# A change to a kernel

A Trainium2 kernel in raw Bass. Each change is traced through the code before it is run; then its result is given, and at the end why.

## The inputs

From the reference program:

~~~python
kernel_name = 'mk_adaln_d2_jaxref_r4_12a803'
~~~

The reference program's inputs, by name, type and shape:

~~~text
L0_attn_x: float32 [4, 1024, 256]
L0_attn_Wq: float32 [256, 256]
L0_attn_bq: float32 [256]
L0_attn_Wk: float32 [256, 256]
L0_attn_bk: float32 [256]
L0_attn_Wv: float32 [256, 256]
L0_attn_bv: float32 [256]
L0_attn_Wo: float32 [256, 256]
L0_attn_bo: float32 [256]
L0_ffn_Wg: float32 [256, 256]
L0_ffn_bg: float32 [256]
L0_ffn_We: float32 [8, 256, 256]
L0_ffn_be: float32 [8, 256]
L0_c: float32 [4, 256]
L0_wmod: float32 [256, 1536]
L1_attn_W_qkv: float32 [256, 3072]
L1_attn_b_qkv: float32 [3072]
L1_attn_W_out: float32 [1024, 256]
L1_attn_b_out: float32 [256]
L1_ffn_ln1_w: float32 [256]
L1_ffn_c_attn_w: float32 [256, 768]
L1_ffn_c_proj_w: float32 [256, 256]
L1_ffn_ln2_w: float32 [256]
L1_ffn_router_w: float32 [256, 8]
L1_ffn_w1: float32 [256, 4096]
L1_ffn_w2: float32 [4096, 256]
L1_c: float32 [4, 256]
L1_wmod: float32 [256, 1536]
~~~

## The kernel

This version passes the check below. Parts that the changes do not touch are left out, as marked.

~~~python
from contextlib import ExitStack
import concourse.bass as bass
from concourse import mybir
F32 = mybir.dt.float32
BF16 = mybir.dt.bfloat16
U32 = mybir.dt.uint32
ALU = mybir.AluOpType
ACT = mybir.ActivationFunctionType
AX = mybir.AxisListType.X
P = 128
B = 4
N = 1024
D = 256
NT = N // P
KC = D // P
EPS = 1e-5
TOPK = 32
E = 8
F = 512
FC = F // P
NEG_REPLACED = -3.0e38
class Attn:
    def __init__(self, name, slot, head, topk, bias, mask):
        self.name, self.slot, self.topk, self.bias = name, slot, topk, bias
        self.hg = P // slot
        self.groups = 16 // self.hg
        self.scale = float(head) ** -0.5
        self.mask = mask
        self.narrow = head == 16
        self.units = NT * self.hg
        self.pairs = self.units // 2
        self.order = (0, 2, 4, 6, 7, 5, 3, 1) if topk or slot == 64 else tuple(range(NT))
        self.chunks = [(i // 4 + 1) for i in self.order for _ in range(self.hg)]
        self.chunk_at = [sum(self.chunks[:u]) for u in range(self.units + 1)]
    def unit(self, u):
        return self.order[u // self.hg], u % self.hg
    def unit_of(self, i, j):
        return self.order.index(i) * self.hg + j
    def seconds(self, u):
        return sum(c == 2 for c in self.chunks[:u])
    def units_before(self, u, back, first):
        n = u - back + 1
        return max(n, 0) if first else n
    def chunks_before(self, u, back, first):
        n = self.units_before(u, back, first)
        return self.chunk_at[n] if n >= 0 else self.chunk_at[n + self.units] - self.chunk_at[-1]
    def each_group(self, eng, b, group, tail):
        with eng.Fori(0, 1) as g:
            group(g, b * self.groups + g, True)
        with eng.Fori(1, self.groups) as g:
            group(g, b * self.groups + g, False)
        tail(self.groups - 1, b * self.groups + (self.groups - 1))
A0 = Attn("a0", 32, 16, True, True, 0)
A1 = Attn("a1", 64, 64, False, True, 1)
A2 = Attn("a2", 32, 16, False, False, 0)
LNS = ["n0", "n1", "n2", "n3", "n4", "n5"]
class Chain:
    def __init__(self, eng, sem):
        self.eng, self.sem, self.n = eng, sem, 0
    def mark(self, ins):
        ins.then_inc(self.sem, 1)
        self.n += 1
        return self.n
    def need(self, n):
        self.eng.wait_ge(self.sem, n)
    def restart(self):
        self.eng.wait_ge(self.sem, self.n)
        self.eng.sem_clear(self.sem)
        self.n = 0
def build(nc, x, ct, wmod, wqkv, bqk, bv, wo, bo, ffn_wg, ffn_bg, ffn_we, ffn_be, ln_w, router_w, w1, w2, out):
    ctx = ExitStack()
    with ctx:
        def sb(name, shape, dt=F32):
            return ctx.enter_context(nc.sbuf_tensor(name, shape, dt))
        def ps(name, shape, dt=F32):
            return ctx.enter_context(nc.psum_tensor(name, shape, dt))
        def sem(name):
            return ctx.enter_context(nc.semaphore(name))
        mod_dram = nc.dram_tensor("mod_rows", (B, 2, 6, D), F32, kind="Internal").ap()
        pA = [ps(f"pA{i}", [P, N]) for i in range(2)]
        pT = [ps(f"pT{i}", [P, 512]) for i in range(2)]
        pO = ps("pO", [P, N])
        ident = sb("ident", [P, P])
        identm = sb("identm", [P, P], BF16)
        tri = sb("tri", [P, 2, P], BF16)
        iota8 = sb("iota8", [P, E])
        mhalf = sb("mhalf", [P, NT])
# ... lines 88 to 95 left out
        X = sb("X", [P, NT, D])
        Z = sb("Z", [P, NT, D])
# ... lines 98 to 107 left out
        bv_bc = sb("bv_bc", [P, P])
# ... lines 109 to 121 left out
        oall_w = stack[:, 1, :, :].rearrange("p h n -> p (h n)").bitcast(F32).rearrange("p (g n) -> p g n", g=8)
        ssb = sb("ssb", [P, 4, N])
        work = sb("work", [P, 2, N])
        pr = sb("pr", [P, 4, N])
        prT = sb("prT", [P, 4, N])
        keep = sb("keep", [P, 2, N], BF16)
# ... lines 128 to 131 left out
        vals = sb("vals", [P, 4, TOPK])
        nmax = sb("nmax", [P, 4])
        rsum = sb("rsum", [P, 32])
        rinv = sb("rinv", [P, 32])
# ... lines 136 to 151 left out
        H = [pr[:, 2 * i:2 * i + 2, :].rearrange("p a (f n) -> p (a f) n", n=512) for i in range(2)]
# ... lines 153 to 184 left out
        only = {"narrow": ("wn", "pn", "fn", "hn", "rn", "st", "vn", "vw", "vg"), "wide": ("w", "eqk", "ev"),
                "topk": ("cp", "th", "k", "p", "rs"), "plain": (), "bias": ("bs",)}
        at = {}
        for a in (A0, A1, A2):
            without = only["wide" if a.narrow else "narrow"] + (() if a.topk else only["topk"])\
                + (() if a.bias else only["bias"])
            at[a.name] = {k: sem(f"{a.name}_{k}") for k in (
# ... lines 192 to 223 left out
                "x",
            ) if k not in without}
        f0 = {k: sem(f"f0_{k}") for k in (
            "w",
# ... lines 228 to 250 left out
        N_WLD = 16 * 9
        TERMS = ((0, 0), (0, 1), (1, 0), (0, 2), (2, 0), (1, 1))
        KROWS = 16 * len(TERMS)
# ... lines 254 to 256 left out
        def _(sp):
# ... lines 258 to 277 left out
            def group_weights(a, g):
                s = at[a.name]
                sp.dma_start(wq, gw_d[a.name][bass.ds(g, 1)].rearrange("a p k n -> (a p) k n"))\
                  .then_inc(s["w"], 16)
                if a.bias:
                    sp.dma_start(bqk_sb[:, :], bqk[1][bass.ds(g, 1)].rearrange("a p n -> (a p) n"))\
                      .then_inc(s["w"], 16)
                    sp.dma_start(bv_bc[:, :], bv[1][bass.ds(g, 1)].partition_broadcast(P)
                                 .rearrange("p a n -> p (a n)")).then_inc(s["w"], 16)
            with sp.Fori(0, B) as b:
                sp.wait_ge(s_out, b * 16)
                sp.dma_start(X[:, :, :], x[bass.ds(b, 1)].rearrange("a (t p) d -> p (a t) d", p=P))\
                  .then_inc(s_bld, 16)
                sp.dma_start(fmr[0:24, :], mod_dram[bass.ds(b, 1)]
                             .rearrange("a l j (c p) -> (a l j c) p", p=P)).then_inc(s_bld, 16)
                for i, (l, j) in enumerate(((0, 2), (0, 5), (1, 2), (1, 3), (1, 4), (1, 5))):
                    sp.dma_start(bc[:, i, :], mod_dram[bass.ds(b, 1), l, j, :].partition_broadcast(P)
                                 .rearrange("p a n -> p (a n)")).then_inc(s_bld, 16)
                prev = None
                for n, a in enumerate((A0, A1, A2)):
                    if prev is not None:
                        sp.wait_ge(at[prev.name]["y"], b * NT + NT)
                    sp.dma_start(wo_sb[:, 0:a.groups, :], wo[n]).then_inc(at[a.name]["wo"], 16)
                    if a.narrow:
                        s = at[a.name]
                        sp.dma_start(wqn, wqkv[n]).then_inc(s["wn"], 16)
                        for c in range(KC):
                            for part_no in range(3):
                                if part_no < 2:
                                    sp.wait_ge(s["hn"], b * 8 + 4 * c + 2 * part_no + 2)
                                else:
                                    sp.wait_ge(s["rn"], b * 8 + 4 * c + 4)
                                for side in range(2):
                                    q = 2 * c + side
                                    src = lowp[:, q, :] if part_no == 2 else part[:, 2 * q + part_no, :]
                                    for t, term in enumerate(TERMS):
                                        if term[side] == part_no:
                                            sp.dma_start(stack[16 * t:16 * t + 16, side, 8 * c:8 * c + 8, :],
                                                         src).then_inc(s["st"], 16)
                    else:
                        group_weights(a, 0)
                        with sp.Fori(0, a.groups - 1) as g:
                            sp.wait_ge(at[a.name]["s"], (b * a.groups + g) * a.units + 1)
                            group_weights(a, g + 1)
                    if a is A0:
                        sp.wait_ge(at["a0"]["y"], b * NT + NT)
                        sp.dma_start(we, ffn_we).then_inc(f0["w"], 16)
                    prev = a
                sp.wait_ge(at["a2"]["y"], b * NT + NT)
                def expert(par, e):
                    sp.dma_start(w1_sb[par], w1[bass.ds(e, 1)].rearrange("a p k n -> (a p) k n"))\
                      .then_inc(m1["w%d" % par], 16)
                    sp.dma_start(w2_sb[par], w2[bass.ds(e, 1)].rearrange("a p k n -> (a p) k n"))\
                      .then_inc(m1["w%d" % par], 16)
                expert(0, 0)
                with sp.Fori(0, E // 2 - 1) as ep:
                    it = b * (E // 2) + ep
                    sp.wait_ge(m1["y"], it * 2 * NT)
                    expert(1, ep * 2 + 1)
                    sp.wait_ge(m1["y"], it * 2 * NT + NT)
                    expert(0, ep * 2 + 2)
                sp.wait_ge(m1["y"], (b * (E // 2) + E // 2 - 1) * 2 * NT)
                expert(1, E - 1)
                sp.wait_ge(s_fin, b + 1)
                sp.dma_start(out[bass.ds(b, 1)].rearrange("a (t p) d -> p (a t) d", p=P), X[:, :, :])\
                  .then_inc(s_out, 16)
            sp.wait_ge(s_out, B * 16)
        @block.gpsimd
        def _(pool):
            c = Chain(pool, s_const)
            c.mark(pool.memset(ident[:, :], 0.0))
            c.mark(pool.memset(identm[:, :], 0.0))
            c.mark(pool.memset(tri[:, :, :], 0.0))
            c.mark(pool.memset(mhalf[:, :], -0.5))
            c.mark(pool.memset(fmr[:, :], 0.0))
            c.mark(pool.memset(ones2[:, :], 1.0))
            c.mark(pool.iota(iota8[:, :], pattern=[[1, E]], base=0, channel_multiplier=0,
                             allow_small_or_imprecise_dtypes=True))
            c.need(c.n)
            c.mark(pool.affine_select(out=ident[:, :], in_=ident[:, :], compare_op=ALU.not_equal, fill=1.0,
                                      base=0, pattern=[[-1, P]], channel_multiplier=1))
            c.mark(pool.affine_select(out=identm[:, :], in_=identm[:, :], compare_op=ALU.not_equal, fill=80.0,
                                      base=0, pattern=[[-1, P]], channel_multiplier=1))
            for m, value in ((0, -(2.0 ** 90)), (1, -125.0)):
                c.mark(pool.affine_select(out=tri[:, m, :], in_=tri[:, m, :], compare_op=ALU.is_ge, fill=value,
                                          base=0, pattern=[[-1, P]], channel_multiplier=1))
            def norm(n, b):
                for h in range(2):
                    pool.wait_ge(ln[n]["var"], b * 2 + h + 1)
                    pool.tensor_tensor(rstd[:, 4 * h:4 * h + 4], ve[:, 4 * h:4 * h + 4], mhalf[:, 0:4], ALU.pow)\
                        .then_inc(ln[n]["rs"], 1)
            def narrow(a, b):
                s = at[a.name]
                U = a.units
                steps = 1 + (a.pairs if a.topk else 0)
                def group(g, it, first):
                    carried = [0]
                    def carrier():
                        pool.wait_ge(s["vw"], it * steps + carried[0])
                        pool.tensor_tensor(thr[:, :], ones2[:, :], ones2[:, :], ALU.mult).then_inc(s["vw"], 1)
                        carried[0] += 1
                    def values():
                        pool.wait_ge(s["vn"], b * 4 + 4)
                        pool.wait_ge(s["pv"], it * a.pairs)
                        carrier()
                        pool.tensor_copy(vs[:, :, :], vall[:, bass.ds(g, 1), :, :].rearrange("p a t d -> p (a t) d"))\
                            .then_inc(s["vg"], 1)
                    def select(p):
# ... lines 386 to 390 left out
                        for u in us:
                            pool.tensor_scalar(keep[:, u % 2, 0:w], ssb[:, u % 4, 0:w],
                                               vals[:, u % 4, TOPK - 1:TOPK], None, ALU.is_ge)\
                                .then_inc(s["k"], 1)
                        for u in us:
                            pool.wait_ge(s["k"], it * U + u + 1)
                            pool.wait_ge(s["e"], it * U + u + 1)
                            pool.tensor_tensor(pr[:, u % 4, 0:w], keep[:, u % 2, 0:w], pr[:, u % 4, 0:w],
                                               ALU.mult).then_inc(s["p"], 1)
                    if not a.topk:
                        values()
                        return
# ... lines 403 to 407 left out
            with pool.Fori(0, B) as b:
                norm("n0", b)
                narrow(A0, b)
                norm("n1", b)
                pool.memset(qm, 0.0).then_inc(s_qz, 1)
                for n in LNS[2:5]:
                    norm(n, b)
                narrow(A2, b)
                norm("n5", b)
        N_CONST = 11
        @block.scalar
        def _(act):
            chain = Chain(act, ac)
            act.wait_ge(s_mld, 48)
            act.activation(csig[:, :, :, :], ctile[:, :, :, :], ACT.Exp, scale=-1.0).then_inc(s_cexp, 1)
            act.wait_ge(s_wld, N_WLD)
            def norm(n, b, scale, shift):
                s = ln[n]
                for idx in range(4):
                    half, c = idx // 2, idx % 2
                    act.wait_ge(s["tr"], b * 4 + idx + 1)
                    act.activation(hT[:, c, half * 512:half * 512 + 512], pT[idx % 2][:, :], ACT.Identity,
                                   scale=scale[:, c:c + 1],
                                   bias=shift[:, c:c + 1] if shift is not None else 0.0).then_inc(s["ev"], 1)
            def project_narrow(a, b):
                s = at[a.name]
                if a.bias:
                    act.mul(bq_n[:, :], bqk_n[:, 0, :], a.scale).then_inc(s["bs"], 1)
                    act.wait_ge(s["bs"], b + 1)
                for c in range(KC):
                    for x in range(2):
                        q = 2 * c + x
                        act.wait_ge(s["pn"], b * 4 + q + 1)
                        bias = (bq_n if x == 0 else bqk_n[:, 1, :])[:, c:c + 1] if a.bias else 0.0
                        act.activation(full[:, q, :], pA[x][:, :], ACT.Identity, scale=a.scale if x == 0 else 1.0,
                                       bias=bias).then_inc(s["fn"], 1)
                    for x in range(2):
                        q = 2 * c + x
                        act.wait_ge(s["fn"], b * 4 + q + 1)
                        act.activation(part[:, 4 * c + 2 * x, :], full[:, q, :], ACT.Copy).then_inc(s["hn"], 1)
                    for x in range(2):
                        q = 2 * c + x
                        act.wait_ge(s["rn"], b * 8 + 4 * c + x + 1)
                        act.activation(part[:, 4 * c + 2 * x + 1, :], full[:, q, :], ACT.Copy).then_inc(s["hn"], 1)
            def attention(a, b):
                s = at[a.name]
                U, CH = a.units, a.chunk_at[-1]
                nw = 48 if a.bias else 16
                if a.narrow:
                    project_narrow(a, b)
                def row_sum(u, it, first):
                    w = (a.unit(u)[0] + 1) * P
                    act.wait_ge(s["p"], it * U + u + 1)
                    act.wait_ge(s["rs"], it * U + a.units_before(u, 2, first))
                    act.activation(junk[:, u % 2, 0:w], pr[:, u % 4, 0:w], ACT.Copy,
                                   accum_out=rsum[:, u:u + 1]).then_inc(s["rs"], 1)
                def out_of_psum(u, it, c0, first):
                    i, j = a.unit(u)
                    for c in range(c0, a.chunks[u]):
                        q = a.chunk_at[u] + c
                        w = min(i + 1 - 4 * c, 4) * P
                        act.wait_ge(s["t"], it * CH + q + 1)
                        act.wait_ge(s["pv"], it * a.pairs + (max(u // 2 - 1, 0) if first else u // 2 - 1))
                        act.activation(prT[:, u % 4, c * 512:c * 512 + w], pT[q % 2][:, 0:w], ACT.Copy)\
                           .then_inc(s["te"] if c == 0 else s["te2"], 1)
                def inverse(it):
                    act.wait_ge(s["bc"], it + 1)
                    act.wait_ge(s["o"], it)
                    for h in range(2):
                        act.activation(rbc[:, h * 512:h * 512 + 512], pT[h][:, :], ACT.Copy).then_inc(s["be"], 1)
                def group(g, it, first):
                    if not a.narrow:
                        act.wait_ge(s["w"], it * nw + nw)
                        act.mul(bq_s[:, :], bqk_sb[:, 0:1], a.scale).then_inc(s["bs"], 1)
                        act.wait_ge(s["bs"], it + 1)
                        act.wait_ge(s_qz, b + 1)
                        act.wait_ge(s["pj"], it * 3 + 1)
                        for j in range(a.hg):
                            sl = slice(j * a.slot, (j + 1) * a.slot)
                            act.activation(qm[sl, j, :], pA[0][sl, :], ACT.Identity, scale=a.scale,
                                           bias=bq_s[sl, :]).then_inc(s["eqk"], 1)
                        act.wait_ge(s["pj"], it * 3 + 2)
                        act.activation(kT, pA[1][:, :], ACT.Identity, bias=bqk_sb[:, 1:2])\
                           .then_inc(s["eqk"], 1)
                        if not first:
                            inverse(it - 1)
                    def copy(u):
                        w = (a.unit(u)[0] + 1) * P
                        act.wait_ge(s["s"], it * U + u + 1)
                        act.wait_ge(s["p"], it * U + a.units_before(u, 4, first))
                        act.activation(ssb[:, u % 4, 0:w], pA[u % 2][:, 0:w], ACT.Copy).then_inc(s["cp"], 1)
                    def exp_topk(u):
                        w = (a.unit(u)[0] + 1) * P
                        act.wait_ge(s["mx"], it * a.pairs + u // 2 + 1)
                        act.wait_ge(s["rs"], it * U + a.units_before(u, 4, first))
                        act.wait_ge(s["t"], it * CH + a.chunks_before(u, 4, first))
                        act.activation(pr[:, u % 4, 0:w], ssb[:, u % 4, 0:w], ACT.Exp,
                                       bias=nmax[:, u % 4:u % 4 + 1]).then_inc(s["e"], 1)
                    def exp_plain(u):
                        w = (a.unit(u)[0] + 1) * P
                        if u == 0:
                            act.wait_ge(s["ri"], it)
                        act.wait_ge(s["s"], it * U + u + 1)
                        act.wait_ge(s["mx"], it * U + u + 1)
                        act.wait_ge(s["t"], it * CH + a.chunks_before(u, 4, first))
                        act.activation(pr[:, u % 4, 0:w], pA[u % 2][:, 0:w], ACT.Exp,
                                       bias=nmax[:, u % 4:u % 4 + 1],
                                       accum_out=rsum[:, u:u + 1]).then_inc(s["e"], 1)
                    if a.topk:
                        copy(0)
                        copy(1)
                        for p in range(a.pairs):
                            for u in (2 * p, 2 * p + 1):
                                exp_topk(u)
                            for u in (2 * p + 2, 2 * p + 3):
                                if u < U:
                                    copy(u)
                            if p == 0 and not first:
                                end(it - 1)
                            if p == 1 and not first:
                                act.wait_ge(s["ri"], it)
                            if p >= 1:
                                for u in (2 * p - 2, 2 * p - 1):
                                    row_sum(u, it, first)
                                if p == 1 and not first:
                                    inverse(it - 1)
                                for u in (2 * p - 2, 2 * p - 1):
                                    out_of_psum(u, it, 0, first)
                    else:
                        for u in range(U):
                            exp_plain(u)
                            if a.narrow and u == 1 and not first:
                                inverse(it - 1)
                            if u >= 1:
                                out_of_psum(u - 1, it, 1, first)
                        out_of_psum(U - 1, it, 1, first)
                def end(it):
                    for u in (U - 2, U - 1):
                        row_sum(u, it, False)
                    for u in (U - 2, U - 1):
                        out_of_psum(u, it, 0, False)
                def tail(g, it):
                    if a.topk:
                        end(it)
                    inverse(it)
                a.each_group(act, b, group, tail)
            with act.Fori(0, B) as b:
                act.wait_ge(s_fmt, b + 1)
                act.activation(fm[:, :, :, :].rearrange("p l j c -> p (l j c)"), pT[0][:, 0:24], ACT.Copy)\
                   .then_inc(s_fm, 1)
                act.wait_ge(s_fm, b + 1)
# ... lines 559 to 562 left out
                for t in range(NT):
                    act.activation(lg[:, t, :], lg[:, t, :], ACT.Exp, bias=gsm[:, t, 0:1],
                                   accum_out=gsm[:, t, 1:2]).then_inc(f0["se"], 1)
                norm("n2", b, fm[:, 1, 1, :], fm[:, 1, 0, :])
# ... lines 567 to 570 left out
                act.wait_ge(m1["df"], b + 1)
                act.activation(gsm[:, :, 1], gsm[:, :, 0], ACT.Exp).then_inc(m1["e1"], 1)
                with act.Fori(0, E // 2) as ep:
                    it = b * (E // 2) + ep
                    for par in range(2):
                        for half in range(2):
                            for f in range(FC):
                                q = (par * 2 + half) * FC + f
                                act.wait_ge(m1["h"], it * 4 * FC + q + 1)
                                act.wait_ge(m1["y"], it * 2 * NT + max((par * 2 + half - 1) * 4, 0))
                                act.activation(H[half][:, f, :], pA[q // 2 % 2][:, q % 2 * 512:q % 2 * 512 + 512],
                                               ACT.Gelu).then_inc(m1["ge"], 1)
        @block.tensor
        def _(pe):
            pe.wait_ge(s_const, N_CONST)
            pe.wait_ge(s_csil, 1)
            for l in range(2):
                if l:
                    pe.wait_ge(s_mrow, 1)
                for c in range(3):
                    for k in range(KC):
                        mm = pe.matmul(pA[c // 2][0:B, c % 2 * 512:c % 2 * 512 + 512], csig[:, l, k, :],
                                       wm_sb[l][:, k, c * 512:c * 512 + 512], start=(k == 0), stop=(k == KC - 1))
                mm.then_inc(s_mmm, 1)
            pe.wait_ge(s_wld, N_WLD)
            def norm(n, b):
                s = ln[n]
                for idx in range(4):
                    half, c = idx // 2, idx % 2
                    if c == 0:
                        pe.wait_ge(s["xn"], b * NT + 4 * half + 4)
                    if idx >= 2:
                        pe.wait_ge(s["ev"], b * 4 + idx - 1)
                    for t in range(4):
                        mm = pe.transpose(pT[idx % 2][:, t * P:t * P + P],
                                          xn[:, 4 * half + t, c * P:c * P + P], ident[:, :])
                    mm.then_inc(s["tr"], 1)
            def project_narrow(a, b, n):
                s = at[a.name]
                pe.wait_ge(ln[n]["ev"], b * 4 + 4)
                pe.wait_ge(s["wn"], b * 16 + 16)
                for c in range(KC):
                    for x in range(2):
                        if c:
                            pe.wait_ge(s["fn"], b * 4 + x + 1)
                        for h in range(2):
                            for k in range(KC):
                                mm = pe.matmul(pA[x][:, h * 512:h * 512 + 512],
                                               wqn[:, k, x * D + c * P:x * D + c * P + P],
                                               hT[:, k, h * 512:h * 512 + 512],
# ... lines 621 to 623 left out
                for t in range(NT):
                    if t >= 4:
                        pe.wait_ge(s["vn"], b * 4 + t // 2 - 1)
                    for k in range(KC):
                        mm = pe.matmul(pA[t // 2 % 2][:, t % 2 * 512:t % 2 * 512 + 512], hT[:, k, t * P:t * P + P],
                                       wqn[:, k, 2 * D:2 * D + 4 * P], start=(k == 0), stop=(k == KC - 1))
                    mm.then_inc(s["pj"], 1)
            def attention(a, b, n):
                s = at[a.name]
                U, CH = a.units, a.chunk_at[-1]
                nw = 48 if a.bias else 16
                done = s["cp"] if a.topk else s["e"]
                U2 = a.seconds(U)
                def free(q, it):
                    if q < 0:
                        pe.wait_ge(s["te"], it * U)
                        pe.wait_ge(s["te2"], it * U2)
                        pe.wait_ge(s["o"], it)
                        return
                    u = next(u for u in range(U) if a.chunk_at[u + 1] > q)
                    if q == a.chunk_at[u]:
                        pe.wait_ge(s["te"], it * U + u + 1)
                    else:
                        pe.wait_ge(s["te2"], it * U2 + a.seconds(u + 1))
                def turn(u, it):
                    i, j = a.unit(u)
                    pe.wait_ge(s["p"] if a.topk else s["e"], it * U + u + 1)
                    for c in range(a.chunks[u]):
                        q = a.chunk_at[u] + c
                        free(q - 2, it)
                        for kb in range(4 * c, min(4 * c + 4, i + 1)):
                            mm = pe.transpose(pT[q % 2][:, kb % 4 * P:kb % 4 * P + P],
                                              pr[:, u % 4, kb * P:kb * P + P], ident[:, :])
                        mm.then_inc(s["t"], 1)
                def values(p, it, halves=(0, 1)):
# ... lines 659 to 663 left out
                    if p == 0:
                        pe.wait_ge(s["o"], it)
                        if a.narrow:
                            pe.wait_ge(s["vg"], it + 1)
                    for kb in range(0 if 0 in halves else mid, i + 1 if 1 in halves else mid):
# ... lines 669 to 676 left out
                def broadcast(it):
                    pe.wait_ge(s["te"], it * U + U)
                    pe.wait_ge(s["te2"], it * U2 + U2)
                    pe.wait_ge(s["ri"], it + 1)
                    for i in range(NT):
                        for j in range(a.hg):
                            sl = slice(j * a.slot, (j + 1) * a.slot)
                            u = a.unit_of(i, j)
                            mm = pe.matmul(pT[i // 4][sl, i % 4 * P:i % 4 * P + P],
                                           rinv[:, u:u + 1].to_broadcast([P, a.slot]), ident[:, :],
                                           start=True, stop=True)
                    mm.then_inc(s["bc"], 1)
                def tail_turns(it):
                    if a.topk:
                        turn(U - 2, it)
                        turn(U - 1, it)
                        values(a.pairs - 2, it)
                def tail_end(it):
                    values(a.pairs - 1, it)
                    broadcast(it)
                def group(g, it, first):
                    if first and a.narrow:
                        pe.wait_ge(s["vn"], b * 4 + 4)
                        pe.wait_ge(s["st"], (b + 1) * 16 * 2 * KC * len(TERMS))
                    elif first:
                        pe.wait_ge(ln[n]["ev"], b * 4 + 4)
                    if not a.narrow:
                        pe.wait_ge(done, it * U)
                        pe.wait_ge(s["w"], it * nw + nw)
                        for w in range(2):
                            for h in range(2):
                                for k in range(KC):
                                    mm = pe.matmul(pA[w][:, h * 512:h * 512 + 512], wq[:, k, w * P:w * P + P],
                                                   hT[:, k, h * 512:h * 512 + 512],
                                                   start=(k == 0), stop=(k == KC - 1))
                            mm.then_inc(s["pj"], 1)
                        if not first:
                            tail_turns(it - 1)
                            tail_end(it - 1)
                        pe.wait_ge(s["eqk"], it * (a.hg + 1) + a.hg)
                        for t in range(NT):
                            for k in range(KC):
                                mm = pe.matmul(pA[0][:, t * P:t * P + P], hT[:, k, t * P:t * P + P],
                                               wq[:, k, 2 * P:3 * P], start=(k == 0), stop=(k == KC - 1))
                        mm.then_inc(s["pj"], 1)
                        pe.wait_ge(s["eqk"], it * (a.hg + 1) + a.hg + 1)
                        pe.wait_ge(s["ev"], it + 1)
                    def scores(u):
                        i, j = a.unit(u)
                        pe.wait_ge(done, it * U + a.units_before(u, 2, first or not a.narrow))
                        w = (i + 1) * P
                        for lo in range(0, w, 512):
                            hi = min(lo + 512, w)
                            if a.narrow:
                                h = g * a.hg + j
                                q = stack[0:KROWS, 0, bass.ds(h, 1), i * P:i * P + P].rearrange("p a n -> p (a n)")
                                k = stack[0:KROWS, 1, bass.ds(h, 1), lo:hi].rearrange("p a n -> p (a n)")
                            else:
                                q, k = qm[:, j, i * P:i * P + P], kT[:, lo:hi]
                            mm = pe.matmul(pA[u % 2][:, lo:hi], q, k, start=True, stop=(hi < w))
                        mm = pe.matmul(pA[u % 2][:, w - P:w], identm[:, :], tri[:, a.mask, :],
                                       start=False, stop=True)
                        mm.then_inc(s["s"], 1)
                    for u in range(2):
                        scores(u)
                    if a.narrow and not a.topk and not first:
                        tail_turns(it - 1)
                        tail_end(it - 1)
                    for p in range(a.pairs):
                        for u in (2 * p, 2 * p + 1):
                            if u + 2 < U:
                                scores(u + 2)
                            if not a.topk:
                                turn(u, it)
                                if p:
                                    values(p - 1, it, (u % 2,))
                        if a.topk:
                            if p == 0 and not first:
                                tail_turns(it - 1)
                            if p == 1 and not first:
                                tail_end(it - 1)
                            if p >= 1:
                                turn(2 * p - 2, it)
                                turn(2 * p - 1, it)
                            if p >= 2:
                                values(p - 2, it)
                def tail(g, it):
                    tail_turns(it)
                    tail_end(it)
                if a.narrow:
                    project_narrow(a, b, n)
                a.each_group(pe, b, group, tail)
                pe.wait_ge(s["o"], b * a.groups + a.groups)
                pe.wait_ge(s["wo"], b * 16 + 16)
                pe.wait_ge(s["te"], (b * a.groups + a.groups) * U)
                pe.wait_ge(s["te2"], (b * a.groups + a.groups) * a.seconds(U))
                oall = oall_n if a.narrow else oall_w
                for t in range(NT):
                    if t >= 2:
                        pe.wait_ge(s["x"], b * NT + t - 1)
                    for g in range(a.groups):
                        mm = pe.matmul(pT[t % 2][:, 0:D], oall[:, g, t * P:t * P + P], wo_sb[:, g, :],
                                       start=(g == 0), stop=(g == a.groups - 1))
                    mm.then_inc(s["y"], 1)
            with pe.Fori(0, B) as b:
# ... lines 782 to 786 left out
                norm("n1", b)
                pe.wait_ge(ln["n1"]["ev"], b * 4 + 4)
                for t in range(NT):
                    if t >= 2:
# ... lines 791 to 796 left out
                def experts(t):
                    for half in range(2):
                        if t >= 1:
                            pe.wait_ge(f0["yc"], b * 2 * NT + 2 * t + half - 1)
                        for e2 in range(2):
                            e = 4 * half + 2 * e2
                            for k in range(KC):
                                mm = pe.matmul(pA[half][:, e2 * 512:e2 * 512 + 512], hT[:, k, t * P:t * P + P],
                                               we[:, k, e:e + 2, :], start=(k == 0), stop=(k == KC - 1))
                        mm.then_inc(f0["y"], 1)
# ... lines 807 to 812 left out
                for t in range(NT):
                    if t >= 2:
                        pe.wait_ge(f0["x"], b * NT + t - 1)
                    pe.matmul(pT[t % 2][:, 0:D], gT[:, t * P:t * P + P], be[:, :], start=True, stop=True)\
                      .then_inc(f0["yb"], 1)
                    if t:
# ... lines 819 to 823 left out
                norm("n5", b)
                pe.wait_ge(ln["n5"]["ev"], b * 4 + 4)
                for t in range(NT):
                    for k in range(KC):
# ... lines 828 to 830 left out
                with pe.Fori(0, E // 2) as ep:
                    it = b * (E // 2) + ep
                    def hidden(r):
# ... lines 834 to 836 left out
                        for f in range(FC):
                            q = r * FC + f
                            pe.wait_ge(m1["ge"], it * 4 * FC + max(q - 3, 0))
                            for k in range(KC):
                                mm = pe.matmul(pA[q // 2 % 2][:, q % 2 * 512:q % 2 * 512 + 512],
                                               w1_sb[par][:, k, f * P:f * P + P],
                                               hT[:, k, half * 512:half * 512 + 512],
                                               start=(k == 0), stop=(k == KC - 1))
                            mm.then_inc(m1["h"], 1)
                    def down(r):
                        par, half = r // 2, r % 2
                        if r == 0:
                            pe.wait_ge(m1["df"], b + 1)
                        pe.wait_ge(m1["ge"], it * 4 * FC + (r + 1) * FC)
                        for t in range(4):
                            q = r * 4 + t
                            pe.wait_ge(m1["z"], it * 2 * NT + max(q - 1, 0))
                            for f in range(FC):
                                mm = pe.matmul(pT[q % 2][:, 0:D], H[half][:, f, t * P:t * P + P],
                                               w2_sb[par][:, f, :], start=(f == 0), stop=(f == FC - 1))
                            mm.then_inc(m1["y"], 1)
# ... lines 858 to 863 left out
        def _(v):
# ... lines 865 to 896 left out
            def stats(t, src):
                ch.need(ch.mark(v.bn_stats(st[:, t, :], src[:, t, :])))
                ch.mark(v.bn_aggr(mv[:, t, :], st[:, t, :]))
            def variance(n, h):
                ch.need(ch.n)
                v.tensor_scalar(ve[:, 4 * h:4 * h + 4], mv[:, 4 * h:4 * h + 4, 1], EPS, None, ALU.add)\
                 .then_inc(ln[n]["var"], 1)
            def normal(n, b, src, h):
                v.wait_ge(ln[n]["rs"], b * 2 + h + 1)
                for t in range(4 * h, 4 * h + 4):
                    v.tensor_scalar(xn[:, t, :], src[:, t, :], mv[:, t, 0:1], rstd[:, t:t + 1],
                                    ALU.subtract, ALU.mult).then_inc(ln[n]["xn"], 1)
            def norm(n, b, src):
                for h in range(2):
                    at0 = ch.n
                    for t in range(4):
                        ch.mark(v.bn_stats(st[:, 4 * h + t, :], src[:, 4 * h + t, :]))
                    for t in range(4):
                        ch.need(at0 + t + 1)
                        ch.mark(v.bn_aggr(mv[:, 4 * h + t, :], st[:, 4 * h + t, :]))
                    variance(n, h)
                for h in range(2):
                    normal(n, b, src, h)
            def norm_on_the_way(n, t, added, b, src):
                if t:
                    v.wait_ge(added, b * NT + t)
                    stats(t - 1, src)
                    if t == 4:
                        variance(n, 0)
            def norm_end(n, added, b, src):
                normal(n, b, src, 0)
                v.wait_ge(added, b * NT + NT)
                stats(NT - 1, src)
                variance(n, 1)
                normal(n, b, src, 1)
            def attention(a, b):
                s = at[a.name]
                U, CH = a.units, a.chunk_at[-1]
                nw = 48 if a.bias else 16
                if a.narrow:
                    for c in range(KC):
                        for x in range(2):
# ... lines 939 to 947 left out
                    for t2 in range(4):
                        v.wait_ge(s["pj"], b * NT + 2 * t2 + 2)
                        psv = pA[t2 % 2][:, :].rearrange("p (t g d) -> p g t d", t=2, d=P)
                        if a.bias:
                            v.tensor_tensor(vall[:, :, 2 * t2:2 * t2 + 2, :], psv,
# ... lines 953 to 957 left out
                ch.restart()
                oall = oall_n if a.narrow else oall_w
                def inverse(it):
                    v.wait_ge(s["rs"] if a.topk else s["e"], it * U + U)
                    v.reciprocal(rinv[:, 0:U], rsum[:, 0:U]).then_inc(s["ri"], 1)
                def normalise(g, it):
                    v.wait_ge(s["pv"], it * a.pairs + a.pairs)
                    v.wait_ge(s["be"], it * 2 + 2)
                    v.tensor_tensor(oall[:, bass.ds(g, 1), :].rearrange("p a n -> p (a n)"), pO[:, :], rbc[:, :],
                                    ALU.mult).then_inc(s["o"], 1)
                def tail(g, it):
                    inverse(it)
                    normalise(g, it)
                def group(g, it, first):
                    def select(p):
# ... lines 973 to 976 left out
                        if p:
                            ch.need(ch.n)
                        v.wait_ge(s["k"], it * U + a.units_before(us[0], 3, first))
                        v.wait_ge(s["cp"], it * U + us[0] + 2)
                        ch.mark(v.memset(step[:, :], 0.0))
                        for u in us:
                            last[u] = ch.mark(v.max(vals[:, u % 4, 0:8], ssb[:, u % 4, 0:w]))
                        ch.need(last[us[1]])
                        v.wait_ge(s["e"], it * U + a.units_before(us[0], 3, first))
                        c = us[0] % 4
                        v.tensor_scalar(nmax[:, c:c + 2], vals[:, c:c + 2, 0], -1.0, None, ALU.mult)\
                         .then_inc(s["mx"], 1)
                        for r in range(TOPK // 8 - 1):
                            for u in us:
                                ch.need(last[u])
                                src = ssb[:, u % 4, 0:w] if r == 0 else work[:, u % 2, 0:w]
                                last[u] = ch.mark(v.match_replace(
                                    out=work[:, u % 2, 0:w], in_to_replace=vals[:, u % 4, 8 * r:8 * r + 8],
                                    in_values=src, imm_value=NEG_REPLACED))
                            for u in us:
                                ch.need(last[u])
                                m = v.max(vals[:, u % 4, 8 * r + 8:8 * r + 16], work[:, u % 2, 0:w])
                                if r < TOPK // 8 - 2:
                                    last[u] = ch.mark(m)
                                else:
                                    m.then_inc(s["th"], 1)
                    def rowmax(u):
                        w = (a.unit(u)[0] + 1) * P
                        v.wait_ge(s["s"], it * U + u + 1)
                        v.wait_ge(s["e"], it * U + a.units_before(u, 4, first))
                        v.tensor_reduce(nmax[:, u % 4:u % 4 + 1], pA[u % 2][:, 0:w], AX, ALU.max,
                                        negate=True).then_inc(s["mx"], 1)
                    def out_of_psum(u):
                        w = min(a.unit(u)[0] + 1, 4) * P
                        q = a.chunk_at[u]
                        v.wait_ge(s["t"], it * CH + q + 1)
                        v.wait_ge(s["pv"], it * a.pairs + (max(u // 2 - 1, 0) if first else u // 2 - 1))
                        v.tensor_copy(prT[:, u % 4, 0:w], pT[q % 2][:, 0:w]).then_inc(s["te"], 1)
                    if a.topk:
                        for p in range(a.pairs):
                            select(p)
                            if p == 1 and not first:
                                inverse(it - 1)
                            if p == 2 and not first:
                                normalise(g - 1, it - 1)
                        ch.restart()
                        return
                    if not a.narrow:
                        if not first:
                            tail(g - 1, it - 1)
                        v.wait_ge(s["w"], it * nw + nw)
                        v.wait_ge(s["pj"], it * 3 + 3)
                        psv = pA[0][:, :].rearrange("p (t n) -> p t n", n=P)
                        v.tensor_tensor(vs[:, :, :], psv, bv_bc[:, :].unsqueeze(1).to_broadcast([P, NT, P]),
                                        ALU.add).then_inc(s["ev"], 1)
                    rowmax(0)
                    if a.narrow and not first:
                        inverse(it - 1)
                    rowmax(1)
                    if a.narrow and not first:
                        normalise(g - 1, it - 1)
                    for u in range(U):
# ... lines 1039 to 1042 left out
            def project(a, b, dst, bias, gate_row, n_next):
                s = at[a.name]
                for t in range(NT):
                    norm_on_the_way(n_next, t, s["x"], b, dst)
                    v.wait_ge(s["y"], b * NT + t + 1)
                    y = pT[t % 2][:, 0:D]
                    if bias is not None:
                        n = ch.mark(v.tensor_tensor(tmp[t % 2], y, bias, ALU.add))
                        ch.need(n)
# ... lines 1052 to 1056 left out
            with v.Fori(0, B) as b:
# ... lines 1058 to 1067 left out
                for t in range(NT):
                    ch.mark(v.max(v8[:, t, :], lg[:, t, :]))
                for t in range(NT):
                    ch.need(second + t + 1)
# ... lines 1072 to 1089 left out
                for t in range(NT):
                    norm_on_the_way("n2", t, f0["x"], b, X)
                    made = [0, 0]
                    for e in range(E):
                        c = e % 2
                        src = pA[e // 4][:, e % 4 * D:e % 4 * D + D]
                        if e % 4 == 0:
                            v.wait_ge(f0["y"], b * 2 * NT + 2 * t + e // 4 + 1)
# ... lines 1098 to 1163 left out
                with v.Fori(0, E // 2) as ep:
                    it = b * (E // 2) + ep
                    for q in range(2 * NT):
                        par, t = q // NT, q % NT
                        v.wait_ge(m1["y"], it * 2 * NT + q + 1)
                        v.wait_ge(m1["z"], it * 2 * NT + max(q - NT + 1, 0))
                        v.scalar_tensor_tensor(out=Z[:, t, :], in0=pT[q % 2][:, 0:D],
                                               scalar=gate[:, t, bass.ds(ep * 2 + par, 1)], in1=Z[:, t, :],
# ... lines 1172 to 1181 left out
_INS = ["x", "ct", "wmod0", "wmod1", "wqkv0", "wqkv1", "wqkv2", "bqk0", "bqk1", "bv0", "bv1", "wo0", "wo1", "wo2",
        "bo0", "bo1", "ffn_wg", "ffn_bg", "ffn_we", "ffn_be", "ln_w", "router_w", "w1", "w2"]
def kernel(**inp):
# ... lines 1185 to 1187 left out
    def slots(w, slot):
        w = np.asarray(w)
        d = w.shape[-1] // 16
        w = w.reshape(w.shape[:-1] + (16, d))
        if d < slot:
            pad = np.zeros(w.shape[:-1] + (slot - d,), w.dtype)
            w = np.concatenate([w, pad], axis=-1)
        return w.reshape(w.shape[:-2] + (16 * slot // P, P))
    def group(wq, wk, wv, slot):
        ws = [slots(w, slot).reshape(KC, P, -1, P).transpose(2, 1, 0, 3) for w in (wq, wk, wv)]
        return np.ascontiguousarray(np.concatenate(ws, axis=3))
    def spread(w):
        w = np.asarray(w)
        return w.reshape(w.shape[:-1] + (KC, 8, 16)).swapaxes(-1, -2).reshape(w.shape)
    def narrow(wq, wk, wv):
        wq, wk = spread(wq), spread(wk)
        w = np.concatenate([wq, wk, slots(wv, 32).reshape(D, 4 * P)], axis=1)
        return np.ascontiguousarray(w.reshape(KC, P, N).transpose(1, 0, 2))
    def out_weights(w, slot):
        return np.ascontiguousarray(slots(np.asarray(w).T, slot).transpose(2, 1, 0))
# ... lines 1208 to 1236 left out
    for name in _INS:
        arrays[f"in_{name}"] = np.ascontiguousarray(arr[name])
        ap[name] = nc.dram_tensor(f"in_{name}", arr[name].shape, F32, kind="ExternalInput").ap()
    out = nc.dram_tensor("out_0", (B, N, D), F32, kind="ExternalOutput").ap()
# ... lines 1241 to 1247 left out
~~~

## The check

Each version is built for the chip and then run in the instruction-level simulator with its race detector on. The run must end, and the outputs must be finite and agree with the reference within bounds. A version can fail by a data race, a semaphore race, a deadlock, NaN or inf, wrong values, a read of memory that it has not written, or a refusal by the build. The simulator fills memory that was never written with NaN and refuses most reads of bytes that still belong to an earlier tile. The race detector takes semaphore waits and drains, with what follows from them, as order. Queue order serves between TensorE's matmuls and transposes, except in the row-tile case below; on another engine it does not order a compute instruction's write after an earlier compute instruction's read, whatever the distance. It also counts as data races, when nothing orders them, two engines on one PSUM bank and 32-partition quadrant, reads included; two matmuls from different row tiles of one tiling mode into one bank and quadrant; and two Pool instructions in which different Q7 cores both read or both write the same 16 partitions, the cores being counted from each operand's start partition. A wait on an engine's compute instruction covers its earlier compute instructions. Most reads of SBUF or PSUM bytes last written under another tensor's name are refused, padding included.

## Change 1, to the kernel above

~~~diff
--- before.py
+++ after.py
@@ -29,6 +29,7 @@
         self.narrow = head == 16
         self.units = NT * self.hg
         self.pairs = self.units // 2
+        self.even = 0 if self.narrow else 1
         self.order = (0, 2, 4, 6, 7, 5, 3, 1) if topk or slot == 64 else tuple(range(NT))
         self.chunks = [(i // 4 + 1) for i in self.order for _ in range(self.hg)]
         self.chunk_at = [sum(self.chunks[:u]) for u in range(self.units + 1)]
@@ -317,7 +318,7 @@
                     else:
                         group_weights(a, 0)
                         with sp.Fori(0, a.groups - 1) as g:
-                            sp.wait_ge(at[a.name]["s"], (b * a.groups + g) * a.units + 1)
+                            sp.wait_ge(at[a.name]["s"], (b * a.groups + g) * a.units + 2)
                             group_weights(a, g + 1)
                     if a is A0:
                         sp.wait_ge(at["a0"]["y"], b * NT + NT)
@@ -495,7 +496,7 @@
                         w = (a.unit(u)[0] + 1) * P
                         act.wait_ge(s["s"], it * U + u + 1)
                         act.wait_ge(s["p"], it * U + a.units_before(u, 4, first))
-                        act.activation(ssb[:, u % 4, 0:w], pA[u % 2][:, 0:w], ACT.Copy).then_inc(s["cp"], 1)
+                        act.activation(ssb[:, u % 4, 0:w], pA[(u + a.even) % 2][:, 0:w], ACT.Copy).then_inc(s["cp"], 1)
                     def exp_topk(u):
                         w = (a.unit(u)[0] + 1) * P
                         act.wait_ge(s["mx"], it * a.pairs + u // 2 + 1)
@@ -510,7 +511,7 @@
                         act.wait_ge(s["s"], it * U + u + 1)
                         act.wait_ge(s["mx"], it * U + u + 1)
                         act.wait_ge(s["t"], it * CH + a.chunks_before(u, 4, first))
-                        act.activation(pr[:, u % 4, 0:w], pA[u % 2][:, 0:w], ACT.Exp,
+                        act.activation(pr[:, u % 4, 0:w], pA[(u + a.even) % 2][:, 0:w], ACT.Exp,
                                        bias=nmax[:, u % 4:u % 4 + 1],
                                        accum_out=rsum[:, u:u + 1]).then_inc(s["e"], 1)
                     if a.topk:
@@ -720,7 +721,6 @@
                                                wq[:, k, 2 * P:3 * P], start=(k == 0), stop=(k == KC - 1))
                         mm.then_inc(s["pj"], 1)
                         pe.wait_ge(s["eqk"], it * (a.hg + 1) + a.hg + 1)
-                        pe.wait_ge(s["ev"], it + 1)
                     def scores(u):
                         i, j = a.unit(u)
                         pe.wait_ge(done, it * U + a.units_before(u, 2, first or not a.narrow))
@@ -733,11 +733,13 @@
                                 k = stack[0:KROWS, 1, bass.ds(h, 1), lo:hi].rearrange("p a n -> p (a n)")
                             else:
                                 q, k = qm[:, j, i * P:i * P + P], kT[:, lo:hi]
-                            mm = pe.matmul(pA[u % 2][:, lo:hi], q, k, start=True, stop=(hi < w))
-                        mm = pe.matmul(pA[u % 2][:, w - P:w], identm[:, :], tri[:, a.mask, :],
+                            mm = pe.matmul(pA[(u + a.even) % 2][:, lo:hi], q, k, start=True, stop=(hi < w))
+                        mm = pe.matmul(pA[(u + a.even) % 2][:, w - P:w], identm[:, :], tri[:, a.mask, :],
                                        start=False, stop=True)
                         mm.then_inc(s["s"], 1)
                     for u in range(2):
+                        if u and not a.narrow:
+                            pe.wait_ge(s["ev"], it + 1)
                         scores(u)
                     if a.narrow and not a.topk and not first:
                         tail_turns(it - 1)
@@ -1004,7 +1006,7 @@
                         w = (a.unit(u)[0] + 1) * P
                         v.wait_ge(s["s"], it * U + u + 1)
                         v.wait_ge(s["e"], it * U + a.units_before(u, 4, first))
-                        v.tensor_reduce(nmax[:, u % 4:u % 4 + 1], pA[u % 2][:, 0:w], AX, ALU.max,
+                        v.tensor_reduce(nmax[:, u % 4:u % 4 + 1], pA[(u + a.even) % 2][:, 0:w], AX, ALU.max,
                                         negate=True).then_inc(s["mx"], 1)
                     def out_of_psum(u):
                         w = min(a.unit(u)[0] + 1, 4) * P
~~~

### Trace

1. The diff in order.
 - `self.even = 0 if self.narrow else 1`: a new attribute, 0 for A0 and A2, 1 for A1.
 - SP weight loop: the wait on A1's `s` goes from `+ 1` to `+ 2`. It guards `wq`, `bqk_sb` and `bv_bc`.
 - ACT `copy`: the source becomes `pA[(u + a.even) % 2]`.
 - ACT `exp_plain`: same index change.
 - PE `group`: `pe.wait_ge(s["ev"], it + 1)` is removed after the projection.
 - PE `scores`: both matmul targets become `pA[(u + a.even) % 2]`.
 - PE: the `ev` wait returns before `scores(1)` for a wide `a`.
 - DVE `rowmax`: same index change.

2. The attribute. A1 has slot 64 and head 64, so hg = 2, groups = 8, units = 16, pairs = 8, narrow False, even = 1. For A0 and A2 head is 16, so even = 0 and `(u + 0) % 2` is the old index. `copy` runs only under `a.topk`, which only A0 has, so its edit changes nothing. Only A1 moves: even units to `pA[1]`, odd units to `pA[0]`. `even` is set in `__init__` before any use.

3. Do all readers of A1's scores follow the writer? Unit 0 is written to `pA[1][:, 0:128]`, read by `rowmax(0)` from `pA[1]` and by `exp_plain(0)` from `pA[1]`. Unit 1 is in `pA[0]` for all three. Units 14 and 15 are in `pA[1]` and `pA[0]`. Later stages read `pr`, not `pA`. Lines 1039-1042 and 973-976 are left out; the second lies in `select`, which is reached only for A0, where the index is unchanged. The first is the unit loop of A1, and the printed `rowmax` and `out_of_psum` are the helpers for it.

4. `scores(0)` now starts without `ev`. What was in `pA[1]` before? The K projection (w = 1) wrote all 1024 columns and incremented `pj` to it*3+2. ACT reads it in `act.activation(kT, pA[1][:, :], ...)`, the third `eqk` increment of the group, after hg = 2 for `qm`. PE still runs `pe.wait_ge(s["eqk"], it * (a.hg + 1) + a.hg + 1)`, i.e. it*3+3, ahead of `scores(0)`. For it = 0 that is 3, for it = 7 it is 24. All three increments come from ACT and each trip adds exactly three. So the last read of `pA[1]` is done before unit 0 overwrites it, and the operands `qm` and `kT` are complete too. That closes the write after read and the read after write together.

5. What shares time with `scores(0)` now? DVE may be reading `pA[0]` for `vs`. `pA[0]` and `pA[1]` are separate [128, 1024] fp32 tensors of 4096 bytes per partition, two banks each, so no bank is shared. The Trainium skill's PSUM page makes a collision a matter of the same bank and quadrant; different banks run clean. ACT at that point is at `inverse(it - 1)`, which reads `pT`, or waiting in `exp_plain(0)`.

6. `scores(1)` writes `pA[0]`, where the V projection lies. The V matmuls precede it on PE in order, and DVE reads them in `v.tensor_tensor(vs[:, :, :], psv, ...)` with increment `ev`. The moved lines `if u and not a.narrow: pe.wait_ge(s["ev"], it + 1)` stand before `scores(1)`: value 1 at it = 0, 8 at it = 7, 32 at the end of the last batch. ACT's `qm` reads of `pA[0]` were waited for even before the V projection. The overwrite is ordered.

7. Could the moved wait deadlock? At it = 3, PE has done projections, `tail_turns(2)`, `tail_end(2)`, V, `scores(0)`, then waits for `ev` 4. DVE runs `tail(g - 1, it - 1)`, needing `e` 48, `pv` 24 and `be` 6. `e` 48 was already needed by PE at `pe.wait_ge(done, it * U)`. `pv` comes from PE's `tail_end`, already issued. `be` comes from ACT `inverse(2)`, placed before the exps and needing `bc` 3 from PE and `o` 2 from DVE. Then DVE needs `w` and `pj` 12, both available. Nothing in that path waits for `s` of unit 1, and `rowmax(0)` comes after `ev` on DVE. At it = 0 there is no tail and the path is shorter.

8. Does `vs` get read too early? `values` comes after `turn` in the pair loop, behind `scores(1)` and thus the `ev` wait. Part of `values` is left out, but its calls stand after the loop `for u in range(2)`. The `tail_end(it - 1)` call reads the previous `vs`; DVE overwrites it only after `normalise` waited `pv` of the whole previous group. This closes.

9. Reuse inside the unit loop. `scores(2)` targets `pA[1]`, held by unit 0. It waits `done` >= it*16 + units_before(2, 2, True) = it*16 + 1, so `exp_plain(0)` is complete, and that exp waited `mx` >= it*16 + 1, so `rowmax(0)` is complete. `scores(9)` targets `pA[0]`, held by unit 7: it waits it*16 + 8. `scores(15)` waits it*16 + 14, covering unit 13 in `pA[0]`. The parity flip keeps the distance of two.

10. SP. The DMA of the next weights overwrites `wq`, `bqk_sb` and `bv_bc`. Unit 0's `s` increment no longer implies DVE's read of `bv_bc`. The wait is now (b*8+g)*16 + 2: g = 0, b = 0 gives 2; g = 6 gives 98; b = 3, g = 6 gives 482. The second increment of the group belongs to unit 1, issued after `ev`, so the `bv_bc` read is covered. The `bqk_sb` reads (`act.mul` into `bq_s`, bias of `kT`) precede the third `eqk`, waited for. `wq` reads are earlier PE matmuls, and PE matmuls complete in program order. The count 2 cannot be met by another group's increments: each group adds exactly 16 on PE, one `s` per unit.

11. Does the new SP wait stall anything? Group g+1 needs `w` = (it+1)*48, loaded after unit 1 of group g. Unit 1 needs only DVE's `ev` of group g. No cycle arises.

12. Next group and the stage after. In group g+1, projections write both halves after `done` >= it*16, so all exps and row maxima are over. After A1, PE waits `te` and `te2` for all units; every turn was preceded on PE by `pe.wait_ge(s["e"], it * U + u + 1)`, so unit 15's reads of `pA[0]` end before A2's projection writes there. The swap of the last bank is covered.

13. Accumulation flags. Unit 0: w = 128, one matmul `start=True`, stop False, then the mask matmul `start=False` in the same bank of `pA[1]`. The V groups in `pA[0]` are closed before, each with its own `start` and `stop`. A `start` in `pA[1]` clears only that bank, as the skill's PSUM page has it for `first_mm`, so V sums are untouched.

14. Weighing. The riskiest new access is `scores(0)` writing `pA[1]` while DVE still evacuates V from `pA[0]`; it is closed by the `eqk` wait to it*3+3 and the separate banks. The second is the earlier `s` increment, closed by `+ 2` in SP. No fault appears in printed lines; the forecast is that the version passes.

Verdict before the run: it passes the check (chance of passing: 95 in 100).

### Result

The version passed the check.

## Why change 1 passed

A near version failed with a data race:

~~~text
RaceCondition: Single-core race (core 0)
WRITE(bv_bc) without proper synchronization with prior op READ(bv_bc) which is DVE instruction #1303, but this WRITE is only synchronized with DVE instructions through #1302. The current op is SDMA packets on HWDGE queue of SP (qSPDynamicHW) engines 0,1,2,3,4,5,6,7,8,9,10,11,12,13,14,15 (#55 on engine 0).
Prior Instruction I-10364 : DVE TensorTensor wait:S[a1_pj]>=R[DVE_tmp_10361] out=[dt.float32@vs_set:[[1024, 128], [1, 1024]]] in=[dt.float32@pA0_set:[[1024, 128], [1, 1024]], dt.float32@bv_bc_set:[[128, 128], [0, 8], [1, 128]]] op=AluOpType.add  update:S[a1_ev]++1
[cut]
~~~

From that version to this one:

~~~diff
--- before.py
+++ after.py
@@ -319,5 +319,5 @@
                         group_weights(a, 0)
                         with sp.Fori(0, a.groups - 1) as g:
-                            sp.wait_ge(at[a.name]["s"], (b * a.groups + g) * a.units + 1)
+                            sp.wait_ge(at[a.name]["s"], (b * a.groups + g) * a.units + 2)
                             group_weights(a, g + 1)
                     if a is A0:
~~~

The place most likely to break is SP's reload of `bv_bc`. `group_weights(a, g + 1)` overwrites it by DMA, and DVE reads it in the `vs` add that increments `ev`. SP waits on neither `ev` nor DVE directly; it waits on `s`, which PE raises once per unit.

Before the change, `pe.wait_ge(s["ev"], it + 1)` stood ahead of `scores(0)`, so the group's first `s` increment already implied the DVE read. Now PE waits for `ev` only before `scores(1)`, so the first increment says nothing about that read and the second does. The wait `(b * a.groups + g) * a.units + 2` asks for the second.

The near version differs in that one line, with `+ 1`. Its message names the pair: the SP write of `bv_bc` against DVE TensorTensor I-10364, which reads `bv_bc_set` and updates `a1_ev`, with DVE covered only through #1302 while the read is #1303.

The deciding rule, from the check's text and the message: only waits and drains, with what follows from them, order a DMA write after another engine's read. The scores themselves stay safe because `pA[1]` is released by the `eqk` wait and `pA[0]` by the moved `ev` wait.

On a chip. No chip run of this version is shown, and a pass in the simulator leaves that open.

The trace in hindsight. Step 10 decided it: unit 0's increment "no longer implies DVE's read of `bv_bc`", and the second is issued after `ev`. Its values recount: 2, 98 and (3*8+6)*16+2 = 482.

Step 7 holds and its numbers recount: `e` 48, `pv` 24, `be` 6, `ev` 4, `pj` 12. Its "`pv` comes from PE's `tail_end`, already issued" is inferred, because the increments of `pv` are not printed and part of `values` is left out.

Step 3 rested on unprinted lines of DVE's unit loop, step 8 on part of `values`; the pass settles both for the simulator.

To carry over. When a wait is moved later on one engine, find every other engine that used a later increment of that engine as proof of the same event, and check that the count it waits for still comes after the moved wait.
